# A change to a kernel

A Trainium2 kernel in raw Bass. Each change is traced through the code before it is run; then its result is given, and at the end why.

## The inputs

From the reference program:

~~~python
kernel_name = 'mk_gnn_preln_d1_gnn_r8_6d8190'
_drawn_inputs = setup_inputs
def setup_inputs(seed: int=0):
    np.random.seed(seed)
    _w = jnp.asarray
    def _rec_inputs():
        import jax
        import jax.numpy as jnp
        _gk = jax.random.key(seed)
        x = -0.0006008 + 1.001 * jax.random.normal(jax.random.fold_in(_gk, 1), (6250, 256), jnp.float32)
        _s = jax.random.randint(jax.random.fold_in(_gk, 2), (50000,), 0, 6250, jnp.int32)
        _d = jax.random.randint(jax.random.fold_in(_gk, 3), (50000,), 0, 6250, jnp.int32)
        _loop = jnp.arange(6250, dtype=jnp.int32)
        src = jnp.concatenate([_s, _d, _loop])
        dst = jnp.concatenate([_d, _s, _loop])
        _o = jnp.argsort(dst, stable=True)
        src = src[_o]
        dst = dst[_o]
        edge_attr_256 = -0.000128692 + 0.999872 * jax.random.normal(jax.random.fold_in(_gk, 12), (106250, 256), jnp.float32)
        return (x, src, dst, edge_attr_256)
    x, src, dst, edge_attr_256 = _rec_inputs()
    def _L0_gnn_setup():
        import jax, jax.numpy as jnp
        import numpy as np
        N_NODES = 1250
        N_EDGES = 20000
        D_IN = 256
        D_EDGE = 256
        D_HID = 256
        D_OUT = 256
        key = jax.random.key(seed)
        ks = jax.random.split(key, 12)
        s = 1.0 / np.sqrt(D_IN)
        se = 1.0 / np.sqrt(D_EDGE)
        sh = 1.0 / np.sqrt(D_HID)
        return {'nfeat': jax.random.normal(ks[0], (N_NODES, D_IN), dtype=jnp.float32), 'efeat': jax.random.normal(ks[1], (N_EDGES, D_EDGE), dtype=jnp.float32), 'src': jax.random.randint(ks[2], (N_EDGES,), 0, N_NODES, dtype=jnp.int32), 'dst': jax.random.randint(ks[3], (N_EDGES,), 0, N_NODES, dtype=jnp.int32), 'Wq': jax.random.uniform(ks[4], (D_IN, D_HID), jnp.float32, -s, s), 'bq': jax.random.uniform(ks[5], (D_HID,), jnp.float32, -s, s), 'Wk': jax.random.uniform(ks[6], (D_IN, D_HID), jnp.float32, -s, s), 'bk': jax.random.uniform(ks[7], (D_HID,), jnp.float32, -s, s), 'We': jax.random.uniform(ks[8], (D_EDGE, D_HID), jnp.float32, -se, se), 'be': jax.random.uniform(ks[9], (D_HID,), jnp.float32, -se, se), 'Wr': jax.random.uniform(ks[10], (D_HID, D_OUT), jnp.float32, -sh, sh), 'br': jax.random.uniform(ks[11], (D_OUT,), jnp.float32, -sh, sh)}
    _L0_gnn_all = _L0_gnn_setup()
    _L0_gnn_in = {k: v for k, v in _L0_gnn_all.items() if k in ('Wq', 'bq', 'Wk', 'bk', 'We', 'be', 'Wr', 'br')}
    del _L0_gnn_all
    return {'x': x, 'src': src, 'dst': dst, 'edge_attr_256': edge_attr_256, 'L0_gnn_Wq': _L0_gnn_in['Wq'], 'L0_gnn_bq': _L0_gnn_in['bq'], 'L0_gnn_Wk': _L0_gnn_in['Wk'], 'L0_gnn_bk': _L0_gnn_in['bk'], 'L0_gnn_We': _L0_gnn_in['We'], 'L0_gnn_be': _L0_gnn_in['be'], 'L0_gnn_Wr': _L0_gnn_in['Wr'], 'L0_gnn_br': _L0_gnn_in['br']}
def setup_inputs(seed=0):
    import zlib
    import numpy as np
    out = dict(_drawn_inputs(seed))
    spreads = {}
    factors = {'L0_gnn_br': 6.673}
    for name, (base, spread) in spreads.items():
        noise = np.random.default_rng([zlib.crc32(name.encode()), seed]).standard_normal(out[name].shape)
        drawn = base * np.exp(spread * noise) if base else spread * noise
        out[name] = jnp.asarray(drawn.astype(out[name].dtype))
    for name, factor in factors.items():
        out[name] = (out[name] * factor).astype(out[name].dtype)
    return out
~~~

## The kernel

This version passes the check below. Parts that the changes do not touch are left out, as marked.

~~~python
import numpy as np
import concourse.bass as bass
from concourse import mybir
from contextlib import ExitStack
LANES = 128
NODES = 6250
EDGES = 106250
D = 256
HALVES = D // LANES
BLOCKS = 52
ROWS = BLOCKS * LANES
TILES = 4
GROUP = TILES * LANES
GROUPS = -(-EDGES // GROUP)
UNROLL = 4
BODIES = GROUPS // UNROLL
CHUNKS = 2
GPART = GROUPS // CHUNKS
WIN = 48
PASSES = -(-NODES // WIN)
# ... lines 21 to 28 left out
NORM_PARTS = ((0, 4), (4, 8), (8, 16), (16, 28), (28, 40), (40, NODE_BLOCKS))
# ... lines 30 to 33 left out
Q_SPAN = 2 * LANES - WIN
# ... lines 35 to 38 left out
LANE_COPIES = 22
VECTOR_FROM = 11
ROOT_STEPS = (None, 1, 4, 6, 9, 12)
LEAD = 2
OUT_LAG = 6
# ... lines 44 to 49 stand in the diff
def gnn_program(nc, x, dst_groups, dst_lanes, src_lanes, edges, Wq, bq, Wk, bk, We, be, Wr, br, out):
    F32, F32R = mybir.dt.float32, mybir.dt.float32r
    I32, I16 = mybir.dt.int32, mybir.dt.int16
    ALU, ACT, AX = mybir.AluOpType, mybir.ActivationFunctionType, mybir.AxisListType
    k_table = nc.dram_tensor("k_table", (NODE_BLOCKS * LANES, D), F32, kind="Internal").ap()
    q_table = nc.dram_tensor("q_table", (2, NODE_BLOCKS * LANES, D), F32R, kind="Internal").ap()
    rel_table = nc.dram_tensor("rel_table", (GROUPS, GROUP), I16, kind="Internal").ap()
    range_table = nc.dram_tensor("range_table", (2, GROUPS), F32, kind="Internal").ap()
# ... lines 58 to 62 left out
    with ctx:
# ... lines 64 to 70 left out
        window_cols = sb("window_cols", [LANES, PASSES * WIN], I16)
        lane_wrap = sb("lane_wrap", [2 * WIN, 1], F32)
        lane_node = sb("lane_node", [2 * WIN, PASSES], F32)
        lane_raw = lane_node
        lane_id = sb("lane_id", [2 * WIN, 1], F32)
        src_idx = sb("src_idx", [LANES, GROUPS, TILES], I32)
        dst_idx = sb("dst_idx", [LANES, GROUPS, TILES], I32)
        rel_idx = sb("rel_idx", [LANES, GROUPS, TILES], F32)
# ... lines 79 to 82 left out
        ranges = sb("ranges", [LANES, 2, GROUPS], F32)
        spans = sb("spans", [LANES, GROUPS], F32)
        span = sb("span", [LANES, 1], F32)
        behind = sb("behind", [LANES, 1], F32)
        before = sb("before", [LANES, 1], F32)
# ... lines 88 to 90 left out
        win_f = sb("win_f", [LANES, GROUPS], F32)
        win_tab = sb("win_tab", [LANES, GROUPS], I32)
# ... lines 93 to 118 left out
        k_rows = sb("k_rows", [LANES, 4, TILES, D], F32)
        idx = sb("idx", [LANES, 4, TILES], I32)
        q_win = sb("q_win", [2 * WIN + 2, 4, D], F32R)
        rel_row = sb("rel_row", [2 * WIN, 4, GROUP], I16)
        pick = sb("pick", [2 * WIN + 2, 2, GROUP], F32R)
        send = sb("send", [LANES, 2, TILES, WIN], F32R)
        pre = sb("pre", [LANES, 2, TILES * D], F32)
        m_hi = sb("m_hi", [LANES, 2, TILES * D], F32R)
        m_lo = sb("m_lo", [LANES, 2, TILES * D], F32R)
# ... lines 128 to 130 left out
        k_out = k_rows[:, 0:2].rearrange("p s t d -> p (s t d)").rearrange("p (v n) -> p v n", n=2 * D)
        q_parts = m_hi[:].rearrange("p s (b d) -> p b s d", d=D)
        dst_g = pre[0:GPART, 0, :].bitcast(I32).rearrange("p (c e) -> p c e", c=CHUNKS)
        dst_f = pre[0:GPART, 1, :].rearrange("p (c e) -> p c e", c=CHUNKS)
        w_raw = k_rows[:, 2].rearrange("p t d -> p (t d)").rearrange("p (h n) -> p h n", h=HALVES)
        we_raw = k_rows[:, 3, 0:HALVES]
        wr_raw = k_rows[:, 3, HALVES:2 * HALVES]
# ... lines 138 to 146 left out
        pair_hi, pair_lo = pair_ring(hT_hi, m_lo[:, 0]), pair_ring(hT_lo, m_lo[:, 1])
        body_base, ahead = win_f, spans
        gap = rel_g[0:2 * WIN, 0, :]
        p_edge = pb("p_edge", [LANES, 2, TILES * D])
        p_tail = p_edge[:].rearrange("p s (v n) -> p (s v) n", v=2)
# ... lines 152 to 155 left out
        p_first = p_edge[:].rearrange("p s (v n) -> p s v n", v=2)[:, :, :, 0:D]
# ... lines 157 to 211 left out
        s_edge = [sem(f"edge_loaded_{u}") for u in range(UNROLL)]
        s_row = [sem(f"rel_row_loaded_{u}") for u in range(UNROLL)]
        s_win = [sem(f"q_window_loaded_{u}") for u in range(UNROLL)]
        s_rows = [sem(f"k_rows_gathered_{u}") for u in range(UNROLL)]
        s_go = sem("gathers_may_start")
        s_wrote = sem("gather_descriptors_written")
        s_go_act = sem("scalar_may_go_on")
# ... lines 219 to 226 left out
        s_pre = sem("pre_ready")
        s_mhi = sem("m_hi_ready")
# ... lines 229 to 232 left out
        s_ft = sem("ft_added")
        s_xo = sem("out_x_loaded")
        s_xtail = sem("tail_x_loaded")
        s_fhi = sem("ft_hi_ready")
        s_flo = sem("ft_lo_ready")
        s_outp = sem("out_product_done")
        s_fin = sem("out_ready")
        s_out = sem("out_stored")
        s_tail = sem("tail_stored")
        s_blank_sums = sem("sum_rows_blank")
        s_go_sp = sem("sync_may_go_on")
        def after(eng, semaphore, n):
            if isinstance(n, int) and n < 0:
                return
            eng.wait_ge(semaphore, n + 1)
# ... lines 248 to 257 left out
        def visit(it, u):
            body, slot = it + u // UNROLL, u % UNROLL
            return body, slot, body * UNROLL + slot, body // BODIES, body % BODIES
        def window_start(eng, w, ps):
            return nc.s_assert_within(eng.snap(w + ps * WIN), 0, NODE_BLOCKS * LANES - WIN, skip_runtime_bounds_check_because=(
                "either there is one pass, or the window table is all zeros"))
        def passes_of(eng):
            eng.wait_ge(s_tab, 1)
            return eng.value_load(more_passes[0:1, 0:1], min_val=0, max_val=PASSES - 1) * BODIES + BODIES
        def pairs_of_passes(eng):
            eng.wait_ge(s_tab, 1)
            return eng.value_load(more_passes[0:1, 0:1], min_val=0, max_val=PASSES - 1) * (BODIES // 2) + BODIES // 2
        SPAN_STEPS = 4 + 10
        PREP_STEPS = SPAN_STEPS + 4 + CHUNKS + 2
        def out_block(it):
            return (it + OUT_BODIES) % BODIES
        block = ctx.enter_context(nc.Block())
        @block.sync
        def _(sp):
            def load_x(c):
                first, end = NORM_PARTS[c]
                for b0, b1 in ((first + FIRST_Q, min(end + FIRST_Q, NODE_BLOCKS)), (0, end - Q_BODIES)):
# ... lines 280 to 289 left out
            for n, b_ap in enumerate((bq, bk, be)):
# ... lines 291 to 307 left out
            def load_edge(it, u):
                body, slot, n, _, gb = visit(it, u)
                after(sp, s_ehi, n - 4)
                after(sp, s_elo, n - 4)
                g = gb * UNROLL + slot
                src = edges[g] if isinstance(g, int) else edges[bass.ds(g, 1)].rearrange("a p h e -> (a p) h e")
                sp.dma_start(edge[:, slot], src).then_inc(s_edge[slot], 16)
            for i in range(NODE_PAIRS):
# ... lines 316 to 324 left out
                if i == 16:
                    sp.wait_ge(s_range, 32)
                    sp.dma_start(ranges[:], range_table.unsqueeze(0).to_broadcast([LANES, 2, GROUPS]))\
# ... lines 328 to 330 left out
                if i == 21:
                    sp.wait_ge(s_blo, 2)
                    for n, part in enumerate((bq_hi, bq_lo)):
                        sp.dma_start(q_win[2 * WIN + n:2 * WIN + n + 1, :, :].bitcast(F32),
                                     part[:].bitcast(F32).unsqueeze(1).to_broadcast([1, UNROLL, D]))\
# ... lines 336 to 339 left out
            def load_row(it, u):
                body, slot, n, _, gb = visit(it, u)
                after(sp, s_pick, n - 4)
                g = gb * UNROLL + slot
                sp.dma_start(rel_row[:, slot, :], rel_table[bass.ds(g, 1), :].to_broadcast([2 * WIN, GROUP]))\
                    .then_inc(s_row[slot], 16)
            def load_window(it, u):
                body, slot, n, ps, gb = visit(it, u)
                g = gb * UNROLL + slot
                w = sp.value_load(win_tab[0:1, bass.ds(g, 1)], min_val=0, max_val=NODES - WIN)
                w0 = window_start(sp, w, ps)
                after(sp, s_prod, n - 4)
                for s in range(2):
                    sp.dma_start(q_win[s * WIN:(s + 1) * WIN, slot, :].bitcast(F32),
                                 q_table[s, bass.ds(w0, WIN), :].bitcast(F32)).then_inc(s_win[slot], 16)
# ... lines 355 to 367 left out
            for u in range(UNROLL):
# ... lines 369 to 371 left out
            bodies = passes_of(sp)
            sp.wait_ge(s_qfirst, 16 * FIRST_Q)
            for u in range(UNROLL):
# ... lines 375 to 378 left out
            for t, b in enumerate(TAIL):
# ... lines 380 to 384 left out
            def store_out(it):
                target = one_block(out_blocks, out_block(it))
                after(sp, s_fin, it)
                sp.dma_start(target, result[:, 0, :]).then_inc(s_out, 16)
            def loads(it):
# ... lines 390 to 393 left out
                for u in range(UNROLL):
# ... lines 395 to 405 left out
            def later_loads(it):
                for u in range(UNROLL):
# ... lines 408 to 415 left out
            with sp.Fori(3, Q_BODIES) as it:
                loads(it)
            for it in (Q_BODIES, Q_BODIES + 1):
                loads(it)
            sp.wait_ge(s_qnext, Q_BODIES * 16)
            with sp.Fori(Q_BODIES + 2, bodies) as it:
                later_loads(it)
# ... lines 423 to 433 stand in the diff
            linked = [0]
            def link(ins):
                linked[0] += 1
                ins.then_inc(s_norm, 1)
                pool.wait_ge(s_norm, linked[0])
            nc.gpsimd.memset(ident[:], 0.0).then_inc(s_zero, 1)
            nc.gpsimd.iota(lane_raw[:], pattern=[[WIN, PASSES]], base=0, channel_multiplier=1,
# ... lines 441 to 446 left out
            nc.gpsimd.iota(window_cols[:], pattern=[[1, PASSES * WIN]], base=0, channel_multiplier=0,
                           allow_small_or_imprecise_dtypes=True).then_inc(s_later, 1)
            def mean(part):
                blocks = slice(*NORM_PARTS[part])
                m = norm_of(minus_mean, part)
                pool.wait_ge(s_stats, NORM_PARTS[part][1])
                link(nc.gpsimd.tensor_tensor(m, stats[:, blocks, 1], stats[:, blocks, 4], ALU.add))
                nc.gpsimd.tensor_scalar(m, m, -0.5, None, ALU.mult).then_inc(s_mean, 1)
            def variance(part):
                blocks = slice(*NORM_PARTS[part])
                d, v = (norm_of(a, part) for a in (diff, var))
                link(nc.gpsimd.tensor_tensor(d, stats[:, blocks, 1], stats[:, blocks, 4], ALU.subtract))
                link(nc.gpsimd.tensor_tensor(d, d, d, ALU.mult))
                link(nc.gpsimd.tensor_scalar(d, d, D / 4.0, None, ALU.mult))
                link(nc.gpsimd.tensor_tensor(v, stats[:, blocks, 2], stats[:, blocks, 5], ALU.add))
                link(nc.gpsimd.tensor_tensor(v, d, v, ALU.add))
                nc.gpsimd.tensor_scalar(v, v, 1.0 / D, EPS, ALU.mult, ALU.add).then_inc(s_var, 1)
            def refine(part):
# ... lines 465 to 469 left out
                link(nc.gpsimd.tensor_scalar(d, d, -0.5, 1.5, ALU.mult, ALU.add))
                nc.gpsimd.tensor_tensor(r, r, d, ALU.mult).then_inc(s_rstd, 1)
            def later_constants():
# ... lines 473 to 478 left out
                nc.gpsimd.iota(body_base[:], pattern=[[LANES, BODIES], [0, UNROLL]], base=0, channel_multiplier=0,
                               allow_small_or_imprecise_dtypes=True).then_inc(s_later, 1)
            clear_blocks = [slice(c * BLOCKS // CLEARS, (c + 1) * BLOCKS // CLEARS) for c in range(CLEARS)]
# ... lines 482 to 498 left out
            nc.gpsimd.tensor_tensor(shift[:, 0:NODE_BLOCKS], minus_mean[:, 0:NODE_BLOCKS], rstd[:, 0:NODE_BLOCKS],
                                    ALU.mult).then_inc(s_shift, 1)
            for c in clears:
                clear(c)
            for v in range(NODE_PAIRS - NRING, NODE_PAIRS):
# ... lines 504 to 515 stand in the diff
                        engine_sem=s_wrote,
                    ).then_inc(s_rows[slot], 16)
            for u in range(UNROLL):
                if u == 2:
                    pool.wait_ge(s_blo, 1)
                if u == 3:
                    pool.wait_ge(s_esplit, 2)
# ... lines 523 to 531 stand in the diff
                act.wait_ge(s_var, part + 1)
                nc.scalar.activation(norm_of(root, part), norm_of(var, part), ACT.Sqrt).then_inc(s_root, 1)
            act.dma_start(w_raw[:, :, 0:D], Wk.rearrange("(h p) n -> p h n", p=LANES)).then_inc(s_wk, 16)
            act.wait_ge(s_const, 3)
            nc.scalar.activation(table_of[:], ident[:, 0:1], ACT.Sqrt).then_inc(s_table, 1)
            act.wait_ge(s_wk, 16)
            nc.scalar.activation(w_hi[:, :, 0:D], w_raw[:, :, 0:D], ACT.Copy).then_inc(s_wsplit, 1)
            def centre(i, j):
                k = 2 * i + j
                act.wait_ge(s_mean, max(p for p, f in enumerate(FIRST_PAIR) if f <= i) + 1)
                after(act, s_hT, i - 2)
                nc.scalar.activation(hn[:, k % NRING, :], x_all[:, BLOCK_ORDER[k], :], ACT.Relu,
# ... lines 544 to 548 left out
            def copy_k(i):
                act.wait_ge(s_rstd, max(p for p, f in enumerate(FIRST_PAIR) if f <= i) + 1)
# ... lines 551 to 560 left out
            def copy_idx(it, u):
                _, slot, n, _, gb = visit(it, u)
                after(act, s_pre, n - 4)
                nc.scalar.copy(idx[:, slot, :], src_idx[:, bass.ds(gb * UNROLL + slot, 1), :]
                               .rearrange("p a t -> p (a t)")).then_inc(s_idx, 1)
            def edge_high(it, u):
                body, slot, n, _, _ = visit(it, u)
                act.wait_ge(s_edge[slot], 16 * (body + 1))
                after(act, s_prod, n - 2)
                nc.scalar.activation(edge_hi[:, slot % 2], edge[:, slot], ACT.Copy).then_inc(s_ehi, 1)
# ... lines 571 to 574 left out
            for i in range(NODE_PAIRS):
# ... lines 576 to 598 left out
                if i == 16:
                    edge_high(0, 0)
# ... lines 601 to 603 left out
                if i == 20:
                    edge_high(0, 1)
                if i == LANE_COPIES:
                    act.wait_ge(s_lanes, 32)
                    for u in range(3):
                        copy_idx(0, u)
# ... lines 610 to 613 left out
            def make_pick(it, u):
                body, slot, n, ps, _ = visit(it, u)
                act.wait_ge(s_row[slot], 16 * (body + 1))
                after(act, s_prod, n - 2)
                after(act, s_pick, n - 1)
                act.sem_inc(s_go_act, 1)
                nc.scalar.activation(gap[:], rel_row[:, slot, :], ACT.Abs, scale=-1.0,
                                     bias=lane_node[:, bass.ds(ps, 1)]).then_inc(s_gap, 1)
# ... lines 622 to 632 stand in the diff
                after(act, s_turn, n - 2)
                nc.scalar.activation(sum_rows[0:WIN, slot % 2, :], p_sum[0:WIN, 0, 0:D], ACT.Copy)\
                    .then_inc(s_part, 1)
            def ft_high(it):
                block_cols = bass.ds(out_block(it) * LANES, LANES)
                after(act, s_ft, it * UNROLL - 2)
                after(act, s_outp, it - 1)
                act.sem_inc(s_go_act, 1)
                nc.scalar.activation(hT_hi[:, 0, :].rearrange("p (h n) -> p h n", h=HALVES),
                                     ft[:, :, block_cols], ACT.Copy).then_inc(s_fhi, 1)
            def next_h(it):
                after(act, s_hqT, it - 1)
                act.wait_ge(s_xq, (it + 1) * 16)
                act.sem_inc(s_go_act, 1)
                nc.scalar.activation(hq, xq, ACT.Relu, bias=shift[:, bass.ds(it, 1)],
                                     scale=rstd[:, bass.ds(it, 1)]).then_inc(s_hq, 1)
            def next_h_high(it):
                after(act, s_hqT, it)
                after(act, s_qnp, it - 1)
                nc.scalar.activation(hT_hi[:, 1, :], p_next, ACT.Copy).then_inc(s_hqhi, 1)
            def next_q_high(it):
                after(act, s_qnp, it)
# ... lines 655 to 666 stand in the diff
                        next_h_high(it)
# ... lines 668 to 675 stand in the diff
                        ft_high(it)
            act.wait_ge(s_shift, 1)
            bodies = passes_of(act)
            for u in range(2):
                make_pick(0, u)
            steps(0, first=True, q=True)
            with act.Fori(1, Q_BODIES) as it:
# ... lines 683 to 694 stand in the diff
            def link(ins):
                linked[0] += 1
                ins.then_inc(s_prep, 1)
                dve.wait_ge(s_prep, linked[0])
            def row_statistics(k):
                for c, (first, end) in enumerate(NORM_PARTS):
                    if k == first:
# ... lines 702 to 706 left out
            def centre(i):
                k = 2 * i
                dve.wait_ge(s_mean, max(p for p, f in enumerate(FIRST_PAIR) if f <= i) + 1)
# ... lines 710 to 712 left out
                nc.vector.tensor_scalar(hn[:, k % NRING, :], x_all[:, BLOCK_ORDER[k], :], at(minus_mean, k), 0.0,
                                        ALU.add, ALU.max).then_inc(s_hn0, 1)
            def h_lo(i):
                after(dve, s_hhi, i)
                after(dve, s_kp, i - NRING)
                nc.vector.tensor_tensor(pair_lo[i % NRING], p_turn[:, i % 2, :], pair_hi[i % NRING].bitcast(F32),
                                        ALU.subtract).then_inc(s_hlo, 1)
            def first_q_low(v):
                for j in range(2):
                    after(dve, s_qhi, 2 * v + j)
                    nc.vector.scalar_tensor_tensor(q_parts[:, 2 * v + j, 1], p_first[:, v, j],
                                                   at(rstd, BLOCK_ORDER.index(2 * v + j)),
                                                   q_parts[:, 2 * v + j, 0].bitcast(F32), ALU.mult, ALU.subtract)\
                        .then_inc(s_qlo, 1)
            def widest_span():
                dve.wait_ge(s_later, 2)
                dve.wait_ge(s_ranges, 16)
                link(nc.vector.tensor_tensor(spans[:], ranges[:, 1, :], ranges[:, 0, :], ALU.subtract))
                link(nc.vector.tensor_reduce(span[:], spans[:], axis=AX.X, op=ALU.max))
                link(nc.vector.scalar_tensor_tensor(ahead[:], ranges[:, 0, :], float(NODES - WIN), body_base[:],
                                                    ALU.min, ALU.subtract))
            def order_of_windows():
# ... lines 735 to 739 left out
                link(nc.vector.tensor_scalar(narrow[:], span[:], float(WIN - 1), None, ALU.is_le))
                link(nc.vector.tensor_tensor(narrow[:], narrow[:], in_order[:], ALU.mult))
            def window_starts():
                nc.vector.tensor_scalar(win_f[:], ranges[:, 0, :], float(NODES - WIN), narrow[:],
                                        ALU.min, ALU.mult).then_inc(s_prep, 1)
                nc.vector.tensor_scalar(win_g[:], low_g[:], float(NODES - WIN), narrow[0:GPART, :],
                                        ALU.min, ALU.mult).then_inc(s_prep, 1)
                nc.vector.tensor_scalar(more_passes[:], narrow[:], float(1 - PASSES), float(PASSES - 1),
                                        ALU.mult, ALU.add).then_inc(s_prep, 1)
                nc.vector.tensor_scalar(lane_wrap[:], lane_id[:], float(WIN), float(WIN), ALU.is_ge, ALU.mult)\
                    .then_inc(s_prep, 1)
            def group_nodes(c):
                dve.wait_ge(s_prep, SPAN_STEPS + 4)
                nc.vector.tensor_scalar(rel_g[:, c, :], dst_g[:, c, :], win_g[:, c:c + 1], None,
                                        ALU.subtract).then_inc(s_prep, 1)
            def window_table():
                nc.vector.tensor_copy(win_tab[:], win_f[:]).then_inc(s_prep, 1)
                nc.vector.tensor_scalar(lane_node[:], lane_raw[:], lane_wrap[:], None, ALU.subtract)\
                    .then_inc(s_prep, 1)
                dve.wait_ge(s_prep, PREP_STEPS)
                dve.sem_inc(s_tab, 1)
            nc.vector.memset(sum_rows[:], 0.0).then_inc(s_blank_sums, 1)
            nc.vector.memset(pick[2 * WIN:2 * WIN + 2, :, :].bitcast(F32), 1.0).then_inc(s_pick1, 1)
# ... lines 763 to 765 left out
            nc.vector.tensor_tensor(w_lo[:, :, 0:D], w_raw[:, :, 0:D], w_hi[:, :, 0:D].bitcast(F32),
                                    ALU.subtract).then_inc(s_klow, 1)
# ... lines 768 to 771 left out
            for i in range(NODE_PAIRS):
# ... lines 773 to 785 left out
                if i == 13:
                    link(nc.vector.tensor_tensor(dst_f[:], dst_f[:], dst_g[:], ALU.add))
                if i == 14:
                    link(nc.vector.tensor_reduce(low_g[:], dst_f[:], axis=AX.X, op=ALU.min))
                if i == 15:
                    dve.wait_ge(s_wsplit, 2)
                    nc.vector.tensor_tensor(w_lo[:, :, D:2 * D], w_raw[:, :, D:2 * D],
                                            w_hi[:, :, D:2 * D].bitcast(F32), ALU.subtract).then_inc(s_blo, 1)
                if i == 16:
                    dve.wait_ge(s_wload, 16 * 4)
                    nc.vector.tensor_tensor(bias_raw[:, 0, :], bias_raw[:, 0, :], bias_raw[:, 1, :], ALU.add)\
                        .then_inc(s_bias, 1)
                    dve.wait_ge(s_bias, 1)
                    nc.vector.tensor_tensor(bias_raw[:, 0, :], bias_raw[:, 0, :], bias_raw[:, 2, :], ALU.add)\
                        .then_inc(s_bias, 1)
                if i == 17:
                    dve.wait_ge(s_esplit, 1)
                    nc.vector.tensor_tensor(we_lo[:], we_raw[:], we_hi[:].bitcast(F32), ALU.subtract)\
                        .then_inc(s_esplit, 1)
                if i == 18:
                    dve.wait_ge(s_rsplit, 1)
                    nc.vector.tensor_tensor(wr_lo[:], wr_raw[:], wr_hi[:].bitcast(F32), ALU.subtract)\
                        .then_inc(s_rsplit, 1)
                if i == 19:
                    dve.wait_ge(s_bhi, 3)
                    nc.vector.tensor_tensor(bq_lo[:], bias_raw[:, 0, :], bq_hi[:].bitcast(F32), ALU.subtract)\
                        .then_inc(s_blo, 1)
                    nc.vector.tensor_tensor(br_rows[BR_LO:BR_LO + 1, :], br_raw[BR_LO:BR_LO + 1, :],
                                            br_high[BR_LO:BR_LO + 1, :].bitcast(F32), ALU.subtract).then_inc(s_blo, 1)
# ... lines 815 to 824 left out
            def edge_low(it, u):
                body, slot, n, _, _ = visit(it, u)
                after(dve, s_ehi, n)
                nc.vector.tensor_tensor(edge_lo[:, slot % 2], edge[:, slot], edge_hi[:, slot % 2].bitcast(F32),
                                        ALU.subtract).then_inc(s_elo, 1)
            def make_send(it, u):
                body, slot, n, ps, gb = visit(it, u)
                after(dve, s_sum, n - 2)
                rel = rel_idx[:, bass.ds(gb * UNROLL + slot, 1), :].rearrange("p a t -> p (a t)")
                nc.vector.tensor_tensor(
                    send[:, slot % 2], rel.unsqueeze(2).to_broadcast([LANES, TILES, WIN]),
                    window_cols[:, bass.ds(ps * WIN, WIN)].unsqueeze(1).to_broadcast([LANES, TILES, WIN]),
# ... lines 837 to 853 stand in the diff
                w = dve.value_load(win_tab[0:1, bass.ds(gb * UNROLL + slot, 1)], min_val=0, max_val=NODES - WIN)
                return window_start(dve, w, ps)
            def add_sum(it, u, w0):
                _, slot, n, _, _ = visit(it, u)
                after(dve, s_turn, n)
                after(dve, s_ft, n - 1)
                window = ft[:, :, bass.ds(w0, WIN)]
                turned = p_turn[:, 0, 0:D].rearrange("p (h n) -> p h n", h=HALVES)[:, :, 0:WIN]
                nc.vector.tensor_tensor(window, window, turned, ALU.add).then_inc(s_ft, 1)
            def ft_low(it):
                block_cols = bass.ds(out_block(it) * LANES, LANES)
                after(dve, s_ft, it * UNROLL - 1)
                after(dve, s_outp, it - 1)
                nc.vector.tensor_tensor(hT_lo[:, 0, :].rearrange("p (h n) -> p h n", h=HALVES),
                                        ft[:, :, block_cols],
                                        hT_hi[:, 0, :].bitcast(F32).rearrange("p (h n) -> p h n", h=HALVES),
                                        ALU.subtract).then_inc(s_flo, 1)
            def finish(it):
                after(dve, s_outp, it)
                dve.wait_ge(s_xo, (it + 1) * 16)
                if not (isinstance(it, int) and it == 0):
                    dve.wait_ge(s_out, it * 16)
                nc.vector.tensor_tensor(result[:, 0, :], p_res, out_x[:, 0, :], ALU.add).then_inc(s_fin, 1)
            def next_h_low(it):
                after(dve, s_hqhi, it)
                after(dve, s_qnp, it - 1)
                nc.vector.tensor_tensor(hT_lo[:, 1, :], p_next, hT_hi[:, 1, :].bitcast(F32), ALU.subtract)\
                    .then_inc(s_hqlo, 1)
            def next_q_low(it):
# ... lines 883 to 889 stand in the diff
                    if u == 2:
# ... lines 891 to 902 stand in the diff
                    if u == 3 and q:
                        next_q_low(it)
                    if u == 2:
                        if not first:
                            finish(it - 1)
                        ft_low(it)
            for v in range(FIRST_PAIRS):
                first_q_low(v)
            edge_low(0, 0)
            dve.wait_ge(s_lanes, 32)
            nc.vector.tensor_tensor(rel_idx[:], dst_idx[:], win_f[:].unsqueeze(2).to_broadcast(
                [LANES, GROUPS, TILES]), ALU.subtract).then_inc(s_prep, 1)
            edge_low(0, 1)
            dve.wait_ge(s_prep, PREP_STEPS + 1)
            dve.wait_ge(s_cleared, CLEARS)
            bodies = passes_of(dve)
            steps(0, first=True, q=True)
            with dve.Fori(1, Q_BODIES) as it:
# ... lines 921 to 936 stand in the diff
                nc.vector.tensor_tensor(result[:, 1 + t, :], p_tail[:, t, 0:D], out_x[:, 1 + t, :], ALU.add)\
                    .then_inc(s_fin, 1)
        @block.tensor
        def _(pe):
            def split_product(target, a_hi, a_lo, b_hi, b_lo, start=True, stop=True):
                for h in range(HALVES):
                    for n, (a, b) in enumerate(((a_hi, b_hi), (a_hi, b_lo), (a_lo, b_hi))):
# ... lines 944 to 978 left out
            pe.wait_ge(s_klow, 1)
            for i in range(NODE_PAIRS):
                k_product(i)
                if i + 2 < NODE_PAIRS:
                    turn_h(i + 2)
# ... lines 984 to 997 stand in the diff
                                  lambda h: edge_lo[:, slot % 2, h, tile], we_hi, we_lo, stop=False)
                    ins = nc.tensor.matmul(target, pick[:, slot % 2, tile], q_win[:, slot, :],
                                           start=False, stop=True)
                ins.then_inc(s_prod, 1)
            def turn_part(it, u):
                _, slot, n, _, _ = visit(it, u)
                after(pe, s_part, n)
                after(pe, s_ft, n - 1)
                for h in range(HALVES):
# ... lines 1007 to 1023 stand in the diff
                return split_product(target, turned(hT_hi, u), turned(hT_lo, u), wr_hi, wr_lo, start=False)
            def turn_next_h(it):
                after(pe, s_hq, it)
                after(pe, s_qnlo, it - 1)
                for h in range(HALVES):
                    ins = nc.tensor.transpose(p_next[:, h * LANES:(h + 1) * LANES], hq[:, h * LANES:(h + 1) * LANES],
                                              ident[:])
                ins.then_inc(s_hqT, 1)
            def next_q_product(it):
                after(pe, s_hqhi, it)
                after(pe, s_hqlo, it)
                split_product(p_next, turned(hT_hi, 1), turned(hT_lo, 1), wq_hi, wq_lo).then_inc(s_qnp, 1)
            def emit(it):
                after(pe, s_fhi, it)
# ... lines 1038 to 1047 stand in the diff
                        turn_part(it, u - 2)
                    if u == 0 and q:
                        turn_next_h(it)
                    if u == 2 and q:
                        next_q_product(it)
                    if u == 0 and not first:
                        emit(it - 1)
# ... lines 1055 to 1058 left out
            edge_product(0, 0)
            pe.wait_ge(s_rsplit, 2)
            pe.wait_ge(s_blo, 3)
            steps(0, first=True, q=True)
            steps(1, q=True)
            with pe.Fori(1, Q_BODIES // 2) as it:
                steps(it * 2, q=True)
                steps(it * 2 + 1, q=True)
            steps(Q_BODIES)
            with pe.Fori(Q_BODIES // 2 + 1, pairs_of_bodies) as it:
# ... lines 1069 to 1082 stand in the diff
    from concourse.bass_utils import run_bass_kernel_spmd
    padded = GROUPS * GROUP
    x_rows = np.zeros((ROWS, D), np.float32)
    x_rows[:NODES] = x
    src_all = np.zeros((padded,), np.int32)
    src_all[:EDGES] = src
    dst_all = np.full((padded,), NO_NODE, np.int32)
    dst_all[:EDGES] = dst
    edge_all = np.zeros((padded, D), np.float32)
    edge_all[:EDGES] = edge_attr_256
    by_lane = lambda a: np.ascontiguousarray(a.reshape(GROUPS, TILES, LANES).transpose(2, 0, 1))
    arrays = {
        "x": x_rows,
        "dst_groups": dst_all.reshape(GROUPS, GROUP),
        "dst_lanes": by_lane(dst_all),
        "src_lanes": by_lane(src_all),
        "edges": np.ascontiguousarray(edge_all.reshape(GROUPS, GROUP, HALVES, LANES).transpose(0, 3, 2, 1)),
# ... lines 1100 to 1110 left out
~~~

## The check

Each version is built for the chip and then run in the instruction-level simulator with its race detector on. The run must end, and the outputs must be finite and agree with the reference within bounds. A version can fail by a data race, a semaphore race, a deadlock, NaN or inf, wrong values, a read of memory that it has not written, or a refusal by the build. The simulator fills memory that was never written with NaN and refuses most reads of bytes that still belong to an earlier tile. The race detector takes semaphore waits and drains, with what follows from them, as order. Queue order serves between TensorE's matmuls and transposes, except in the row-tile case below; on another engine it does not order a compute instruction's write after an earlier compute instruction's read, whatever the distance. It also counts as data races, when nothing orders them, two engines on one PSUM bank and 32-partition quadrant, reads included; two matmuls from different row tiles of one tiling mode into one bank and quadrant; and two Pool instructions in which different Q7 cores both read or both write the same 16 partitions, the cores being counted from each operand's start partition. A wait on an engine's compute instruction covers its earlier compute instructions. Most reads of SBUF or PSUM bytes last written under another tensor's name are refused, padding included.

## Change 1, to the kernel above

~~~diff
--- before.py
+++ after.py
@@ -44,6 +44,8 @@
 OUT_BODIES = BODIES - OUT_LAG
 TAIL = tuple(range(OUT_BODIES, -(-NODES // LANES)))
 OUT_SPAN = (OUT_LAG - 2) * LANES
+LAST_TILES = -(-EDGES // LANES) - (GROUPS - 1) * TILES
+assert 0 < LAST_TILES < TILES and (PASSES - 1) * WIN >= (OUT_BODIES + 1) * LANES
 assert BODIES % 2 == 0 and Q_BODIES % 2 == 0 and BLOCKS == BODIES and (PASSES - 1) * WIN >= OUT_BODIES * LANES and len(TAIL) < NRING
 assert NODE_BLOCKS * LANES >= PASSES * WIN and Q_BODIES + 2 < BODIES
 assert GROUPS % UNROLL == 0 and GROUPS % CHUNKS == 0 and PASSES * WIN <= ROWS
@@ -423,11 +425,11 @@
             store_out(bodies - 2)
             load_out_x(bodies - 1)
             store_out(bodies - 1)
-            sp.wait_ge(s_out, bodies * 16)
-            sp.sem_inc(s_go_sp, 1)
             for t, b in enumerate(TAIL):
                 sp.wait_ge(s_fin, bodies + t + 1)
                 sp.dma_start(out_blocks[b], result[:, 1 + t, :]).then_inc(s_tail, 16)
+            sp.wait_ge(s_out, bodies * 16)
+            sp.sem_inc(s_go_sp, 1)
             sp.wait_ge(s_tail, 16 * len(TAIL))
         @block.gpsimd
         def _(pool):
@@ -504,12 +506,12 @@
                 k_stored(pool, v)
             for v in range(NODE_PAIRS - NRING, NODE_PAIRS):
                 k_stored(pool, v)
-            def gather(it, u):
+            def gather(it, u, tiles=TILES):
                 _, slot, n, _, _ = visit(it, u)
                 after(pool, s_idx, n)
                 after(pool, s_pre, n - 4)
                 pool.sem_inc(s_go, 1)
-                for j in range(TILES):
+                for j in range(tiles):
                     nc.gpsimd.indirect_dma_start(
                         out=k_rows[:, slot, j, :], out_offset=None, in_=k_table,
                         in_offset=bass.IndirectOffsetOnAxis(ap=idx[:, slot, j:j + 1], axis=0),
@@ -523,9 +525,11 @@
                     pool.wait_ge(s_rsplit, 2)
                 gather(0, u)
             bodies = passes_of(pool)
-            with pool.Fori(1, bodies) as it:
+            with pool.Fori(1, bodies - 1) as it:
                 for u in range(UNROLL):
                     gather(it, u)
+            for u in range(UNROLL):
+                gather(bodies - 1, u, LAST_TILES if u == UNROLL - 1 else TILES)
         @block.scalar
         def _(act):
             def deviation(part):
@@ -622,11 +626,12 @@
                 after(act, s_gap, n)
                 nc.scalar.activation(pick[0:2 * WIN, slot % 2, :], gap[:], ACT.Relu, bias=1.0, scale=-1.0)\
                     .then_inc(s_pick, 1)
-            def message_high(it, u):
+            def message_high(it, u, tiles=TILES):
                 _, slot, n, _, _ = visit(it, u)
+                cols = slice(0, tiles * D)
                 after(act, s_pre, n)
                 after(act, s_sum, n - 2)
-                nc.scalar.activation(m_hi[:, slot % 2, :], p_edge[:, slot % 2, :], ACT.Relu).then_inc(s_mhi, 1)
+                nc.scalar.activation(m_hi[:, slot % 2, cols], p_edge[:, slot % 2, cols], ACT.Relu).then_inc(s_mhi, 1)
             def take_sum(it, u):
                 _, slot, n, _, _ = visit(it, u)
                 after(act, s_sum, n)
@@ -655,12 +660,10 @@
                 if not (isinstance(it, int) and it == 0):
                     act.wait_ge(s_qnext, it * 16)
                 nc.scalar.activation(q_next[:, 0, :], p_next, ACT.Copy).then_inc(s_qnhi, 1)
-            def steps(it, first=False, last=False, q=False):
+            def steps(it, first=False, q=False):
                 for u in range(UNROLL):
-                    if not (last and u + 3 >= UNROLL):
-                        copy_idx(it, u + 3)
-                    if not (last and u + 2 >= UNROLL):
-                        edge_high(it, u + 2)
+                    copy_idx(it, u + 3)
+                    edge_high(it, u + 2)
                     if u == 0 and q:
                         next_h(it)
                     if u == 1 and q:
@@ -668,8 +671,7 @@
                     if u == 3 and q:
                         next_q_high(it)
                     message_high(it, u)
-                    if not (last and u + 2 >= UNROLL):
-                        make_pick(it, u + 2)
+                    make_pick(it, u + 2)
                     if not (first and u < 1):
                         take_sum(it, u - 1)
                     if u == 1:
@@ -683,12 +685,34 @@
                 steps(it, q=True)
             with act.Fori(Q_BODIES, bodies - 1) as it:
                 steps(it)
-            steps(bodies - 1, last=True)
-            take_sum(bodies - 1, UNROLL - 1)
-            act.wait_ge(s_ft, bodies * UNROLL)
-            for t, b in enumerate(TAIL):
+            def tail_high(t):
+                b = TAIL[t]
                 nc.scalar.activation(hT_hi[:, 1 + t, :].rearrange("p (h n) -> p h n", h=HALVES),
                                      ft[:, :, b * LANES:(b + 1) * LANES], ACT.Copy).then_inc(s_fhi, 1)
+            def last_steps(it):
+                copy_idx(it, 3)
+                edge_high(it, 2)
+                message_high(it, 0)
+                make_pick(it, 2)
+                take_sum(it, -1)
+                edge_high(it, 3)
+                message_high(it, 1)
+                make_pick(it, 3)
+                take_sum(it, 0)
+                ft_high(it)
+                message_high(it, 2)
+                act.wait_ge(s_ft, it * UNROLL)
+                act.sem_inc(s_go_act, 1)
+                tail_high(0)
+                take_sum(it, 1)
+                message_high(it, 3, LAST_TILES)
+                take_sum(it, 2)
+                take_sum(it, 3)
+                act.wait_ge(s_ft, it * UNROLL + UNROLL)
+                act.sem_inc(s_go_act, 1)
+                for t in range(1, len(TAIL)):
+                    tail_high(t)
+            last_steps(bodies - 1)
         @block.vector
         def _(dve):
             linked = [0]
@@ -837,17 +861,21 @@
                     ALU.is_equal).then_inc(s_send, 1)
             def add_rows(it, u, last=False):
                 body, slot, n, _, _ = visit(it, u)
-                if not (last and u + LEAD >= UNROLL + 1):
+                tiles = LAST_TILES if last and u == UNROLL - 1 else TILES
+                cols = slice(0, tiles * D)
+                if not (last and u + LEAD >= UNROLL):
                     dve.wait_ge(s_wrote, TILES * (n + LEAD))
                 after(dve, s_prod, n)
-                dve.wait_ge(s_rows[slot], 16 * TILES * (body + 1))
-                nc.vector.tensor_tensor(p_edge[:, slot % 2, :], p_edge[:, slot % 2, :],
-                                        k_rows[:, slot].rearrange("p t d -> p (t d)"), ALU.add).then_inc(s_pre, 1)
-            def message_low(it, u):
+                dve.wait_ge(s_rows[slot], 16 * TILES * body + 16 * tiles)
+                nc.vector.tensor_tensor(p_edge[:, slot % 2, cols], p_edge[:, slot % 2, cols],
+                                        k_rows[:, slot].rearrange("p t d -> p (t d)")[:, cols], ALU.add)\
+                    .then_inc(s_pre, 1)
+            def message_low(it, u, tiles=TILES):
                 _, slot, n, _, _ = visit(it, u)
+                cols = slice(0, tiles * D)
                 after(dve, s_mhi, n)
-                nc.vector.scalar_tensor_tensor(m_lo[:, slot % 2, :], p_edge[:, slot % 2, :], 0.0,
-                                               m_hi[:, slot % 2, :].bitcast(F32), ALU.max, ALU.subtract)\
+                nc.vector.scalar_tensor_tensor(m_lo[:, slot % 2, cols], p_edge[:, slot % 2, cols], 0.0,
+                                               m_hi[:, slot % 2, cols].bitcast(F32), ALU.max, ALU.subtract)\
                     .then_inc(s_mlo, 1)
             def window_of(it, u):
                 _, slot, _, ps, gb = visit(it, u)
@@ -883,7 +911,7 @@
                 after(dve, s_qnhi, it)
                 nc.vector.tensor_tensor(q_next[:, 1, :], p_next, q_next[:, 0, :].bitcast(F32), ALU.subtract)\
                     .then_inc(s_qnlo, 1)
-            def steps(it, first=False, last=False, q=False):
+            def steps(it, first=False, q=False):
                 for u in range(UNROLL):
                     if not (first and u < 3):
                         w0 = window_of(it, u - 3)
@@ -891,12 +919,11 @@
                         after(dve, s_fhi, it)
                     if u == 3:
                         after(dve, s_flo, it)
-                    add_rows(it, u, last)
+                    add_rows(it, u)
                     make_send(it, u)
                     if not (first and u < 3):
                         add_sum(it, u - 3, w0)
-                    if not (last and u + 2 >= UNROLL):
-                        edge_low(it, u + 2)
+                    edge_low(it, u + 2)
                     message_low(it, u)
                     if u == 1 and q:
                         next_h_low(it)
@@ -921,16 +948,44 @@
                 steps(it, q=True)
             with dve.Fori(Q_BODIES, bodies - 1) as it:
                 steps(it)
-            steps(bodies - 1, last=True)
-            for u in range(UNROLL - 3, UNROLL):
-                add_sum(bodies - 1, u, window_of(bodies - 1, u))
-            finish(bodies - 1)
-            for t, b in enumerate(TAIL):
+            def tail_low(t):
+                b = TAIL[t]
                 dve.wait_ge(s_fhi, bodies + t + 1)
                 nc.vector.tensor_tensor(hT_lo[:, 1 + t, :].rearrange("p (h n) -> p h n", h=HALVES),
                                         ft[:, :, b * LANES:(b + 1) * LANES],
                                         hT_hi[:, 1 + t, :].bitcast(F32).rearrange("p (h n) -> p h n", h=HALVES),
                                         ALU.subtract).then_inc(s_flo, 1)
+            def last_steps(it):
+                for u in range(3):
+                    w0 = window_of(it, u - 3)
+                    if u == 2:
+                        after(dve, s_fhi, it)
+                    add_rows(it, u, True)
+                    make_send(it, u)
+                    add_sum(it, u - 3, w0)
+                    if u < 2:
+                        edge_low(it, u + 2)
+                        message_low(it, u)
+                finish(it - 1)
+                ft_low(it)
+                w0 = window_of(it, 0)
+                add_rows(it, 3, True)
+                after(dve, s_flo, it)
+                dve.wait_ge(s_fhi, it + 2)
+                add_sum(it, 0, w0)
+                message_low(it, 2)
+                add_sum(it, 1, window_of(it, 1))
+                make_send(it, 3)
+                message_low(it, 3, LAST_TILES)
+                add_sum(it, 2, window_of(it, 2))
+                finish(it)
+                tail_low(0)
+                w0 = window_of(it, 3)
+                after(dve, s_flo, it + 1)
+                add_sum(it, 3, w0)
+                for t in range(1, len(TAIL)):
+                    tail_low(t)
+            last_steps(bodies - 1)
             dve.wait_ge(s_xtail, 16 * len(TAIL))
             for t, b in enumerate(TAIL):
                 dve.wait_ge(s_outp, bodies + t + 1)
@@ -984,14 +1039,14 @@
             pe.wait_ge(s_blo, 1)
             for v in range(FIRST_PAIRS):
                 first_q_product(v)
-            def edge_product(it, u):
+            def edge_product(it, u, tiles=TILES):
                 body, slot, n, _, _ = visit(it, u)
                 after(pe, s_ehi, n)
                 after(pe, s_elo, n)
                 after(pe, s_pick, n)
                 pe.wait_ge(s_win[slot], 32 * (body + 1))
                 after(pe, s_mlo, n - 2)
-                for j in range(TILES):
+                for j in range(tiles):
                     target = p_edge[:, slot % 2, j * D:(j + 1) * D]
                     tile = slice(j * LANES, (j + 1) * LANES)
                     split_product(target, lambda h: edge_hi[:, slot % 2, h, tile],
@@ -1007,17 +1062,17 @@
                     ins = nc.tensor.transpose(p_turn[:, 0, h * LANES:(h + 1) * LANES],
                                               sum_rows[:, slot % 2, h * LANES:(h + 1) * LANES], ident[:])
                 ins.then_inc(s_turn, 1)
-            def window_sum(it, u):
+            def window_sum(it, u, tiles=TILES):
                 _, slot, n, _, _ = visit(it, u)
                 after(pe, s_send, n)
                 after(pe, s_mhi, n)
                 after(pe, s_mlo, n)
                 after(pe, s_part, n - 1)
-                for j in range(TILES):
+                for j in range(tiles):
                     for m in (m_hi, m_lo):
                         ins = nc.tensor.matmul(p_sum[0:WIN, 0, 0:D], send[:, slot % 2, j, :],
                                                m[:, slot % 2, j * D:(j + 1) * D],
-                                               start=(j == 0 and m is m_hi), stop=(j == TILES - 1 and m is m_lo))
+                                               start=(j == 0 and m is m_hi), stop=(j == tiles - 1 and m is m_lo))
                 ins.then_inc(s_sum, 1)
             def out_product(target, u):
                 nc.tensor.matmul(target, bias_lanes[:], br_rows[:], start=True, stop=False)
@@ -1038,10 +1093,9 @@
                 after(pe, s_flo, it)
                 after(pe, s_fin, it - 1)
                 out_product(p_res, 0).then_inc(s_outp, 1)
-            def steps(it, first=False, last=False, q=False):
+            def steps(it, first=False, q=False):
                 for u in range(UNROLL):
-                    if not (last and u + 1 >= UNROLL):
-                        edge_product(it, u + 1)
+                    edge_product(it, u + 1)
                     if not (first and u < 1):
                         window_sum(it, u - 1)
                     if not (first and u < 2):
@@ -1069,14 +1123,29 @@
                 steps(it * 2 - 1)
                 steps(it * 2)
             bodies = pairs_of_bodies * 2
-            steps(bodies - 1, last=True)
-            turn_part(bodies - 1, UNROLL - 2)
-            emit(bodies - 1)
-            window_sum(bodies - 1, UNROLL - 1)
-            turn_part(bodies - 1, UNROLL - 1)
-            for t in range(len(TAIL)):
+            def tail_product(t):
                 pe.wait_ge(s_flo, bodies + t + 1)
                 out_product(p_tail[:, t, 0:D], 1 + t).then_inc(s_outp, 1)
+            def last_steps(it):
+                edge_product(it, 1)
+                window_sum(it, -1)
+                turn_part(it, -2)
+                emit(it - 1)
+                edge_product(it, 2)
+                window_sum(it, 0)
+                turn_part(it, -1)
+                edge_product(it, 3, LAST_TILES)
+                window_sum(it, 1)
+                turn_part(it, 0)
+                emit(it)
+                turn_part(it, 1)
+                window_sum(it, 2)
+                turn_part(it, 2)
+                window_sum(it, 3, LAST_TILES)
+                turn_part(it, 3)
+                for t in range(len(TAIL)):
+                    tail_product(t)
+            last_steps(bodies - 1)
 def kernel(x, src, dst, edge_attr_256, L0_gnn_Wq, L0_gnn_bq, L0_gnn_Wk, L0_gnn_bk, L0_gnn_We, L0_gnn_be,
            L0_gnn_Wr, L0_gnn_br):
     import concourse.bacc as bacc
~~~

### Trace

1. Hunks in order.
- Constants: adds `LAST_TILES` and an assert on `PASSES`, `WIN`, `OUT_BODIES`.
- Sync: the wait on `s_out` and the `s_go_sp` increment move behind the tail stores.
- Pool: `gather` takes a tile count. The loop ends at `bodies - 1`, and a peeled last body gives slot 3 only `LAST_TILES` gathers.
- Scalar: `message_high` takes a column range. `last_steps` replaces the last body, with `tail_high(0)` early.
- Vector: `add_rows` and `message_low` take column ranges. The `s_wrote` condition and the `s_rows` count change, and `last_steps` reorders the end.
- Tensor: `edge_product` and `window_sum` take tile counts, and `last_steps` places `emit(it)` earlier.

2. Constants. GROUPS = ceil(106250/512) = 208 and BODIES = 52. ceil(106250/128) = 831, and 831 - 207*4 = 3, so LAST_TILES = 3. PASSES = 131, and 130*48 = 6240 >= 47*128 = 6016, so both asserts hold. TAIL is 46, 47, 48. Tile 3 of group 207 holds only padding, whose `dst_all` is `NO_NODE`, so dropping it loses no edge. With several passes, earlier passes keep four tiles and only the very last body drops one.

3. Counts. Let T = bodies-1 and N = 4T. `s_rows[3]` gets 64 per earlier body, then 48. `16 * TILES * body + 16 * tiles` gives 64T+48, the full total, so no partial DMA count is trusted. For other slots the value is 64T+64, as before. `s_wrote` ends at 4N+15. Its waits are u=0: 4(N+2) = 4N+8, and u=1: 4N+12. For u=2 the value would be 4N+16, which is never reached, but `u + LEAD >= UNROLL` skips it. Does skipping it expose data? `s_rows[slot]` still covers landing, so no.

4. Pool. `Fori(1, bodies - 1)` plus the peeled body covers 1..T. `copy_idx` for groups N..N+2 comes from body T-1, and N+3 from `copy_idx(it, 3)`. Nothing is missing or doubled.

5. Partial data in slot 1 of the rings. `edge_product(3)` writes p_edge columns 0:768. `add_rows`, `message_high` and `message_low` use `cols` = 0:768, and `window_sum` reads j = 0..2 of m_hi and m_lo. The stop flag falls on `tiles - 1`. No stale or unwritten column is read. Operands keep equal shapes, and `rearrange(...)[:, cols]` is a plain slice.

6. Could the three reordered queues deadlock? Groups are numbered 0..3 in the last body. Vector u=2 waits for `s_fhi` T+1. `ft_high` needs ft of -2 (vector u=1), take_sum(0), and outp T-1, which `emit(T-1)` gives early. `add_sum(-1)` needs turn -1; the tensor engine has part -1 and ft -2 for it. `finish(T-1)` needs emit(T-1) only, and `ft_low` needs ft -1, so both proceed.

7. `add_rows(3)` precedes `add_sum(0)`. It needs prod 3, which needs ehi 3 (prod 1), pick 3 (prod 1), elo 3 and mlo 1. Both vector items are done at u=1. Tensor work before it is turn_part(-1), so no cycle forms. `dve.wait_ge(s_fhi, it + 2)` needs tail_high(0). That sits after message_high(2) (pre 2 and sum 0, both available) and after `s_ft` >= 4T, which is `add_sum(-1)`. This closes.

8. The rest of that order. turn_part(0) needs part 0 and ft -1. `emit(T)` needs flo T+1 and fin T, both issued before add_sum(0). turn_part(1) needs part 1 (sum 1, turn -1) and ft 0. Vector then does message_low(2) on mhi 2, and add_sum(1) on turn 1. window_sum(2) needs mlo 2 and part 1. make_send(3) needs sum 1. message_low(3) needs mhi 3, hence pre 3 and sum 1. add_sum(2) needs turn 2, hence take_sum(2). window_sum(3) has send 3 and mlo 3, both issued before add_sum(2). `finish(T)` has emit(T), its x load, and the store of T-1. The order is acyclic to the end.

9. Ring reuse. m_lo slot 0 is rewritten by message_low(2), which waits mhi 2, and scalar waited sum 0 before that. For slot 1, mhi 3 follows sum 1. `send` slot 1 waits sum 1. p_sum is restarted by window_sum(2) after part 1. p_turn is rewritten by turn_part(1) after ft 0. Each overwrite has its reader behind a wait.

10. PSUM banks. p_edge slot 0 is banks 0-1 of that tensor and slot 1 is banks 2-3. message_low(2) on slot 0 may overlap message_high(3) on slot 1, in different banks. add_rows(3) on slot 1 may overlap message_high(2) on slot 0, also apart. Tail products enter banks 0, 1, 2. `s_flo` >= bodies+1 comes from tail_low(0), behind message_low(3), and window_sum(3) already waited mhi 3 and mlo 3. The p_res allocation is left out. Previously `finish` already ran unordered beside take_sum, and `emit` beside add_sum, so the moved emit makes no new kind of pairing.

11. Is block 46 final when tail_high(0) reads it? The columns are 5888..6015. The printed pieces are `body_base` = 128*body, `ahead` = start minus base, and OUT_SPAN = 512. The comparison itself is left out. `ft_high` in body `it` reads block it-6 while sum 4it-1 is pending, which requires starts of body it-1 >= (it-5)*128. For body 51 the same rule gives 47*128 = 6016. With many passes the last window starts at 6240. So sums through N-1, awaited by `act.wait_ge(s_ft, it * UNROLL)`, are enough.

12. Races on ft. Scalar's read is ordered before add_sum(0) by `s_fhi` it+2. Vector's ft_low precedes add_sum(0) through `after(dve, s_flo, it)`. tail_low(0)'s read precedes add_sum(3) through `after(dve, s_flo, it + 1)`. What of add_sum(2), a write shortly before tail_low(0) with no semaphore between? Its window starts at 6016 or later and the read ends at 6015, so the bytes differ, and `finish(it)` also lies between. A detector that took address hulls of the two halves might object. The Trainium skill's VectorE page warns of stale same-engine reads after writes, but says one intervening op removes them. Blocks 47 and 48 are read after scalar waited for all sums.

13. Sequence counters. s_fhi runs T+1, T+2, then two more. s_flo runs likewise. s_outp reaches bodies at emit(T), then the tails. s_fin is bodies at finish(T), then the tails. Each is incremented by one engine in the order its waits assume. hT_hi[:, 1] was last read by next_q_product, covered by later tensor waits.

14. Sync. The tail stores read result[:, 1+t], separate from result[:, 0], so they need no `s_out`. Both totals are still awaited at the end.

15. Weighing. No certain fault appears. The riskiest access is the early read of block 46. It is closed by `act.wait_ge(s_ft, it * UNROLL)` and `dve.wait_ge(s_fhi, it + 2)`, with residual doubt on the pair add_sum(2) and tail_low(0). The forecast is a pass.

Verdict before the run: it passes the check (chance of passing: 83 in 100).

### Result

The version passed the check. It also gave the right result on a Trainium2 chip.

## Why change 1 passed

A near version deadlocked:

~~~text
DeadlockException: Deadlock detected!
simulate(): machine quiescent with 9 timeline(s) still parked — deadlock:
  The program has branches, so an instruction said to be still to come may never run.
  Core 0: DVE is stuck at I-3386 (EventSemaphore, just before kernel.py:870): gather_descriptors_written (Sem180) is 831 and must be >= 832. Everything found on this core that adds to it has run; PL I-1558 (DMACopy, kernel.py:515) is the last in program order.
[cut]
~~~

From that version to this one:

~~~diff
--- before.py
+++ after.py
@@ -864,5 +864,5 @@
                 tiles = LAST_TILES if last and u == UNROLL - 1 else TILES
                 cols = slice(0, tiles * D)
-                if not (last and u + LEAD >= UNROLL + 1):
+                if not (last and u + LEAD >= UNROLL):
                     dve.wait_ge(s_wrote, TILES * (n + LEAD))
                 after(dve, s_prod, n)
~~~

The easiest place to break was the count of gather descriptors. Pool now issues only `LAST_TILES` = 3 gathers for the last group. In the single-pass run, `s_wrote` therefore ends at 207·4 + 3 = 831.

`add_rows` waits for `TILES * (n + LEAD)`. At u = 2 of the last body, n = 206, so that wait would ask for 4·208 = 832. The line `if not (last and u + LEAD >= UNROLL):` evaluates 4 >= 4 and skips it. At u = 0 and u = 1 the waits ask for 824 and 828, both reachable.

The near version has `>= UNROLL + 1`, evaluates 4 >= 5 and keeps the wait. Its run stopped with `gather_descriptors_written` at 831 needing 832, which is exactly this arithmetic. In the kernel before the change four gathers were issued, so 832 was reached and that same condition was harmless.

Dropping the wait exposes no data. `dve.wait_ge(s_rows[slot], 16 * TILES * body + 16 * tiles)` still demands each slot's full landing count, with 48 rather than 64 added for the last group.

The deciding rule comes from the code: a wait must not exceed all increments that will ever run. The message confirms it.

The trace in hindsight. Step 3 decided it: 4N+15 with N = 204 is 831, and the skipped value 4N+16 is 832. It also showed that `s_rows` keeps landing covered.

Step 6 is false in "`finish(T-1)` needs emit(T-1) only": `finish` also waits on `s_xo` and `s_out`. Those come from sync, and the pass shows they are met.

Step 10 closed the moved `emit` partly on what ran before, with the `p_res` allocation left out. Step 11 inferred the window-order rule from left-out lines. The pass settles, for the simulator's detector, the doubt on add_sum(2) beside tail_low(0). The chip gave the right result too, though one right result does not prove an order.

To carry over. When a peeled last iteration issues fewer increments, recompute the semaphore's final total and compare it with every look-ahead wait in that iteration, then check that the data of any wait skipped is still covered by a completion count.
